# Masked multi-head self-attention with residual, computed over the kept tokens

A Trainium2 kernel in Tile, and a series of changes to it. Each change is traced through the code, then its result is given.

The kernel ranks the kept tokens of each batch from the mask, gathers their rows of `x` from a DRAM copy with indirect DMAs on the Pool queue, and computes attention among those rows, while `mean_last` fills the row of the other tokens from a mean over all tokens. `late(n)` walks 32 pairs of a batch and two heads, each in 5 slots. In a slot `scores` serves the current pair and `weigh` the current or the preceding one, while tasks from `todo`, sorted by rank, search, gather, collect and finish neighbouring batches. The output projection of most batches is built from seven half-size products whose sums pass through `sides` and `joined` tiles into `od`; `load_rows`, `fetch` and `finish_blocks` add those rows to `x` and turn them back. Every SBUF or PSUM tile takes a slot of its tag at its first write, and the waits between engines and DMAs follow from tracked accesses to the tiles, apart from the manual dependency in `pass_gate`.

## The inputs

The reference program's inputs, by name, type and shape:

~~~text
x: float32 [8, 512, 1024]
cond_2048: float32 [8, 1024]
L0_cond_Wq: float32 [512, 512]
L0_cond_Wo: float32 [512, 512]
~~~

## The kernel

This version passes the check below. Parts that the changes do not touch are left out, as marked.

~~~python
import math
from collections import defaultdict, deque
from contextlib import ExitStack
import concourse.bass as bass
import concourse.tile as tile
from concourse import mybir
from concourse.masks import make_identity
from concourse._compat import with_exitstack
F32 = mybir.dt.float32
I32 = mybir.dt.int32
AF = mybir.ActivationFunctionType
ALU = mybir.AluOpType
AX = mybir.AxisListType
PSUM = bass.MemoryType.PSUM
DRAM = bass.MemoryType.DRAM
NH = 8
NEG = -1e30
BIG = 3.0e38
Q = 32
SHORT = 536
LONG = 576
TINY = 1e-26
@with_exitstack
def attention_of_all_tokens(ctx, tc, x, mask, out, ident, wqT, woT):
    nc = tc.nc
    B, D, T = x.shape
    P = 128
    DK = D // NH
    SCALE = 1.0 / math.sqrt(DK)
    ND = D // P
    NT = T // P
    NB = 512
    NN = T // NB
    G = NB // P
    A = P // Q
    sb = ctx.enter_context(tc.tile_pool(name="gsb", bufs=2))
    ps = ctx.enter_context(tc.tile_pool(name="gps", bufs=2, space=PSUM))
    dr = ctx.enter_context(tc.tile_pool(name="gdr", bufs=2, space=DRAM))
    def bank(name):
        return ps.tile([P, NB], F32, tag="t", name=name, bufs=4)
    xs, cqs, ncs, npens = {}, {}, {}, {}
    def load_batch(b):
        xs[b] = []
        for c in range(ND):
            xt = sb.tile([P, T], F32, tag="x", name=f"x_{b}_{c}", bufs=ND)
            nc.sync.dma_start(xt, x[b, c * P : (c + 1) * P, :])
            xs[b].append(xt)
    def load_mask(b):
        cq = sb.tile([P, NT], F32, tag="cq", name=f"cq_{b}")
        with nc.allow_non_contiguous_dma(reason="a column of the mask"):
            nc.sync.dma_start(cq, mask[b].rearrange("(t p) -> p t", p=P))
        n = sb.tile([P, NB], F32, tag="nc", name=f"nc_{b}")
# ... lines 53 to 58 left out
        npen = sb.tile([P, T], F32, tag="npen", name=f"npen_{b}")
# ... lines 60 to 63 left out
    def prep_tasks(b, pr):
        nm = f"{b}_{pr}"
        qT = sb.tile([P, T], F32, tag="qT", name=f"qT_{nm}", bufs=1)
        def project(n):
# ... lines 68 to 80 left out
            for h in range(2):
                rows = slice(h * DK, (h + 1) * DK)
                q2 = sb.tile([P, T], F32, tag="q2", name=f"q2_{nm}_{h}", bufs=3)
# ... lines 84 to 86 left out
                k2 = sb.tile([P, NB], F32, tag="k2", name=f"k2_{nm}_{h}", bufs=3)
                nc.gpsimd.tensor_tensor(k2, q2[:, 0:NB], ncs[b], ALU.mult)
                q2s[b, pr, h], k2s[b, pr, h] = q2, k2
        def values():
            v = sb.tile([P, T], F32, tag="v", name=f"v_{nm}", bufs=1)
            nc.vector.transpose(
                v.rearrange("p (j b) -> p b j", j=Q), qT.rearrange("p (b j) -> p b j", j=Q)
            )
            vds[b, pr] = dr.tile([P, T], F32, tag="vd", name=f"vd_{nm}", bufs=3)
            nc.sync.dma_start(vds[b, pr], v)
        return [lambda n=n: project(n) for n in range(NN)] + [values]
    vds = {}
    def spread(b, pr, h):
        if (b, pr) not in vds:
            return
        v4 = sb.tile([P, DK, T // Q], F32, tag="v4", name=f"v4_{b}_{pr}_{h}", bufs=2)
        for a in range(A):
            nc.sync.dma_start(
                v4[a * Q : (a + 1) * Q, :, :].rearrange("i (d j) b -> i d (j b)", d=2),
                vds[b, pr][h * DK : (h + 1) * DK, :].rearrange("(d i) n -> i d n", i=Q),
            )
        v4s[b, pr, h] = v4
    es, rs, sums, ris, tes, rbs, cTs, avs = {}, {}, {}, {}, {}, {}, {}, {}
    def scores(u):
# ... lines 111 to 113 left out
        s = ps.tile([P, T], F32, tag="s", name=f"s_{nm}")
# ... lines 115 to 123 left out
        if c == 0:
            sums[b, pr, h] = sb.tile([P, NT], F32, tag="sum", name=f"sum_{nm}")
            rs[b, pr, h] = sb.tile([P, T // Q, NT, Q], F32, tag="r", name=f"r_{nm}")
        e = sb.tile([P, T], F32, tag="e", name=f"e_{nm}", bufs=3)
        least = sb.tile([P, 1], F32, tag="least", name=f"least_{nm}", bufs=4)
# ... lines 129 to 134 left out
        es[u] = e
    def turn(u):
        b, pr, h, c = u
        nc.vector.transpose(
            rs[b, pr, h][:, :, c, :], es.pop(u).rearrange("p (b j) -> p b j", j=Q)
        )
    def invert(head):
        ris[head] = sb.tile([P, NT], F32, tag="ri", name="ri_%d_%d_%d" % head)
        nc.vector.reciprocal(ris[head], sums.pop(head))
    def shares(head):
# ... lines 145 to 149 left out
        rt = sb.tile([NT, P], F32, tag="rt", name=f"rt_{nm}")
        nc.scalar.copy(rt, pt[:NT, :P])
        row = dr.tile([NT, P], F32, tag="row", name=f"row_{nm}")
        nc.sync.dma_start(row, rt)
        if h == 0:
            rbs[b, pr] = sb.tile([P, T], F32, tag="rb", name=f"rb_{nm}", bufs=1)
# ... lines 156 to 159 left out
    def attend(head, part):
# ... lines 161 to 180 left out
        if h == 0:
            tes[b, pr] = [
                sb.tile([P, NT, A, Q], F32, tag=f"te{m}", name=f"te{m}_{nm}", bufs=1)
                for m in range(2)
            ]
            cTs[b, pr] = [
                sb.tile([P, NB], F32, tag="cT", name=f"cT_{nm}_{n}", bufs=10) for n in range(NN)
# ... lines 188 to 207 left out
    def output(b, ec, n):
        nm = f"{b}_{ec}_{n}"
        cols = slice(n * NB, (n + 1) * NB)
        xr = sb.tile([P, NB], F32, tag="xr", name=f"xr_{nm}")
# ... lines 212 to 221 left out
        o = sb.tile([P, NB], F32, tag="o", name=f"o_{nm}")
# ... lines 223 to 270 left out
def attention_of_kept_tokens(ctx, tc, x, mask, wq, wo, out, ident, wqT, woT, verdict, flag):
    nc = tc.nc
    B, D, T = x.shape
    P = 128
    DK = D // NH
    SCALE = 1.0 / math.sqrt(DK)
    ND = D // P
    NT = T // P
    NB = 512
    NN = T // NB
    G = NB // P
    A = P // Q
    NQ = 4
    NC = -(-LONG // P)
    LAST = NC - 1
    LP = LAST * P
    W = NC * P
    assert LP < SHORT < LONG == LP + DK and DK == P // 2
    NK = KH = END = 0
    sizes, places = [], []
    heads = [slice(h * DK, (h + 1) * DK) for h in range(2)]
    def fit_to(n):
        nonlocal NK, KH, END
        NK, KH, END = n, n // 2, n - LP
        assert max(Q, END) in (Q, DK)
        sizes[:] = [P] * LAST + [END]
        places[:] = [slice(END + c * P, END + (c + 1) * P) for c in range(LAST)] + [slice(0, END)]
    sb = ctx.enter_context(tc.tile_pool(name="fsb", bufs=2))
    ps = ctx.enter_context(tc.tile_pool(name="fps", bufs=2, space=PSUM))
    dr = ctx.enter_context(tc.tile_pool(name="fdr", bufs=2, space=DRAM))
    keep = ctx.enter_context(tc.tile_pool(name="keep", bufs=1))
    quadrant = keep.tile([P, A], F32, name="quadrant")
    within = keep.tile([P, Q], F32, name="within")
    key = keep.tile([P, NC], F32, name="key")
    kept = keep.tile([P, B], F32, name="kept")
    origin = keep.tile([P, B, NT], I32, name="origin")
    placed = keep.tile([P, B, NT], F32, name="placed")
    block_origin = keep.tile([P, NT], I32, name="block_origin")
    pads = keep.tile([P, B, NC], F32, name="pads")
    pens = keep.tile([P, B, NC], F32, name="pens")
    blanks = keep.tile([P, B, NC], F32, name="blanks")
    low = keep.tile([P, 2, LAST], F32, name="low")
    lowest = keep.tile([P, DK], F32, name="lowest")
    sums = [keep.tile([P, 2, NC], F32, name=f"sums_{i}") for i in range(2)]
    ris = [keep.tile([P, Q], F32, name=f"ris_{i}") for i in range(2)]
    homes = [keep.tile([B * NT, P], F32, name=f"home_{i}") for i in range(2)]
    seen = {}
    ranks = dr.tile([B * NT, P], F32, name="ranks", bufs=1)
    rows_of_x = [dr.tile([T + 1, D], F32, name=f"xd_{b}", bufs=1) for b in range(B)]
    def bank(name, tag="t"):
        return ps.tile([P, NB], F32, tag=tag, name=name, bufs=2)
# ... lines 322 to 324 left out
    def load_piece(b, r, d, queue=None):
        if r == 0 and d == 0:
            xs[b] = []
        if d == 0:
            xs[b].append(sb.tile([P, ND, NB], F32, tag="x", name=f"x_{b}_{r}", bufs=NN))
        rows = x[b, d * P : (d + 1) * P, r * NB : (r + 1) * NB]
        (queue or nc.sync).dma_start(xs[b][r][:, d, :], rows)
    def turn_first(i):
        n = T // NQ
        if i == 0:
            seen["xt"] = sb.tile([P, D // Q, T // A], F32, tag="whole", name="xt_0", bufs=1)
# ... lines 336 to 342 left out
        for a in range(A):
            rows = rows_of_x[0][:T, a * P : (a + 1) * P]
            to = rows.rearrange("(a k t) c -> a t k c", a=A, t=Q)[i]
            (nc.sync, nc.gpsimd)[a % 2].dma_start(to, xt[a * Q : (a + 1) * Q, :, :])
    def turn(b, i):
        n = T // NQ
        r, at = divmod(i * n, NB)
        xt = sb.tile([P, n // Q, P], F32, tag="xt", name=f"xt_{b}_{i}", bufs=2)
# ... lines 351 to 354 left out
        def store():
            for a in range(A):
                rows = rows_of_x[b][:T, a * P : (a + 1) * P]
                if b < B - 1:
                    to = rows.rearrange("(k a t) c -> a t k c", a=A, t=Q)[i]
                else:
                    to = rows.rearrange("(a k t) c -> a t k c", a=A, t=Q)[i]
                nc.sync.dma_start(to, xt[a * Q : (a + 1) * Q, :, :])
        stores[1].append(store)
    def end_rows(b, queue=None):
        (queue or nc.gpsimd).dma_start(
            rows_of_x[b][T, :].rearrange("(a f) -> a f", a=Q), seen["zero"]
        )
    def add_features(b, i):
        r, d = divmod(i, ND)
        if i == 0:
            xbars[b] = (sb if b else keep).tile([P, ND, NN], F32, tag=f"xbar_{min(b, 1)}", name=f"xbar_{b}")
        junk = sb.tile([P, NB], F32, tag="junka", name=f"junka_{b}_{i}", bufs=1)
        nc.scalar.activation(junk, xs[b][r][:, d, :], AF.Copy, accum_out=xbars[b][:, d, r : r + 1])
    def mean_of(b):
        total = sb.tile([P, ND], F32, tag="total", name=f"total_{b}")
        nc.vector.tensor_tensor(total, xbars[b][:, :, 0], xbars[b][:, :, 1], ALU.add)
        xmeans[b] = sb.tile([P, ND, A], F32, tag="mean", name=f"mean_{b}")
        nc.vector.tensor_tensor(
            xmeans[b],
            total.unsqueeze(2).to_broadcast([P, ND, A]),
            quadrant.unsqueeze(1).to_broadcast([P, ND, A]),
            ALU.mult,
        )
    def place_ranks(b):
        rank = sb.tile([P, T], F32, tag="rank", name=f"rank_{b}", bufs=1)
        found = sb.tile([P, NC], F32, tag="found", name=f"found_{b}")
        if b:
            source = sb.tile([P, NC], I32, tag="source", name=f"source_{b}")
        else:
            source = keep.tile([P, NC], I32, name="source_0")
        searches[b] = rank, found, source
    def load_ranks(b, queue=None):
        place_ranks(b)
        (queue or nc.sync).dma_start(
            searches[b][0],
            ranks[b * NT : (b + 1) * NT, :].rearrange("c p -> (c p)").partition_broadcast(P),
        )
    def search(b, i):
        rank, found, source = searches[b]
        junk = sb.tile([P, T], F32, tag="junk", name=f"junk_{b}_{i}", bufs=1)
        col = slice(i, i + 1)
        n = T - i * P
        nc.vector.tensor_scalar(
            junk[:, :n], rank[:, i * P :], key[:, col], 0.0, ALU.is_le, ALU.add, accum_out=found[:, col]
        )
        nc.vector.tensor_scalar(source[:, col], found[:, col], float(i * P), None, ALU.add)
    def gather(b, i):
        n = sizes[i]
        if i == 0:
            xins[b] = []
        xin = sb.tile([P, D], F32, tag="xin", name=f"xin_{b}_{i}", bufs=NC)
        nc.gpsimd.indirect_dma_start(
            out=xin[:n, :],
            out_offset=None,
            in_=rows_of_x[b],
            in_offset=bass.IndirectOffsetOnAxis(ap=searches[b][2][:n, i : i + 1], axis=0),
        )
        xins[b].append(xin)
    def collect(b, i, tag="t", copy=None):
        n = sizes[i]
        xin = xins[b][i]
        pt = bank(f"xc_{b}_{i}", tag)
        for d in range(ND):
            nc.tensor.transpose(
                pt[:, d * n : (d + 1) * n], xin[:n, d * P : (d + 1) * P], ident[:n, :n]
            )
        (copy or nc.vector.tensor_copy)(
            xcs[b][:, :, i * P : i * P + n],
            pt[:, : ND * n].rearrange("p (d n) -> p d n", d=ND),
        )
    def put_mean(b):
        xcs[b] = sb.tile([P, ND, NK + 1], F32, tag="xc", name=f"xc_{b}", bufs=2)
        pm = bank(f"mean_{b}")
        for d in range(ND):
            nc.tensor.matmul(
                pm[d * Q : (d + 1) * Q, :A], within, xmeans[b][:, d, :], start=True, stop=True
            )
        nc.vector.tensor_scalar(xcs[b][:, :, NK], pm[:, :A], 1.0 / T, None, ALU.mult)
    qTs, qms, vs, tops, biases, shares = {}, {}, {}, {}, {}, {}
    pqs = {}
    def place_queries(pair, tag="t"):
        b, pr = pair
        span = max(Q, END)
        n = NK + -(-(W - NK) // span) * span
        qTs[pair] = sb.tile([P, n], F32, tag="qT", name=f"qT_{b}_{pr}", bufs=2)
        pqs[pair] = [bank(f"pq_{b}_{pr}_{hf}", tag) for hf in range(2)]
# ... lines 447 to 460 left out
    def project(pair, cross, tag="t"):
        b, pr = pair
        if not cross:
            place_queries(pair, tag)
        for d in range(ND):
            for r in range(2):
                rows = slice(r * DK, (r + 1) * DK)
                hf = r ^ cross
                n = KH + hf
                for h in range(2):
                    at = pr * P + h * DK
                    mm = nc.tensor.matmul(
                        pqs[pair][hf][heads[h], :n],
                        wqT[rows, d, at : at + DK],
                        xcs[b][rows, d, hf * KH : hf * KH + n],
                        start=(not cross and d == 0),
                        stop=(cross == 1 and d == ND - 1),
                    )
                    if cross:
# ... lines 480 to 482 left out
    def take_queries(pair):
        b, pr = pair
        qT = qTs[pair]
        lo, hi = pqs.pop(pair)
        note(nc.scalar.copy(qT[:, :KH], lo[:, :KH]))
        nc.vector.tensor_copy(qT[:, KH:NK], hi[:, :KH])
        span = max(Q, END)
# ... lines 490 to 493 left out
        qms[pair] = sb.tile([P, 1], F32, tag="qm", name=f"qm_{b}_{pr}", bufs=4)
        nc.vector.tensor_copy(qms[pair], hi[:, KH : KH + 1])
    def turn_values(pair):
        nm = "%d_%d" % pair
        qT = qTs[pair]
        v = vs[pair] = sb.tile([P, NC, P], F32, tag="v", name=f"v_{nm}", bufs=2)
# ... lines 500 to 518 left out
    def square(pair):
        sq = sb.tile([P, NC, P], F32, tag="sq", name="sq_%d_%d" % pair, bufs=1)
        nc.scalar.activation(sq, vs[pair], AF.Square)
        return sq
    def top_of(pair, sq):
        nm = "%d_%d" % pair
        lengths = sb.tile([P, 2 * NC], F32, tag="len", name=f"len_{nm}")
        nc.vector.tensor_reduce(
            lengths,
            sq.rearrange("p c (h d) -> p (c h) d", h=2),
            axis=AX.X,
            op=ALU.add,
        )
        tops[pair] = sb.tile([P, 1], F32, tag="top", name=f"top_{nm}")
        nc.vector.tensor_reduce(tops[pair], lengths, axis=AX.X, op=ALU.max)
    def bias_of(pair):
# ... lines 535 to 548 left out
        m = sb.tile([P, 3], F32, tag="m", name=f"m_{nm}")
# ... lines 550 to 553 left out
        biases[pair] = sb.tile([P, NC], F32, tag="bias", name=f"bias_{nm}")
        nc.vector.tensor_scalar(biases[pair], pens[:, b, :], m, None, ALU.add)
    def blank_share(pair):
        b, pr = pair
        nm = f"{b}_{pr}"
        share = sb.tile([P, NC], F32, tag="share", name=f"share_{nm}")
        nc.scalar.activation(share, biases[pair], AF.Exp)
        nc.vector.tensor_tensor(share, share, blanks[:, b, :], ALU.mult)
        nc.vector.tensor_tensor(share, pads[:, b, :], share, ALU.subtract)
        shares[pair] = share
# ... lines 564 to 566 left out
    behind = mybir.DependencyInfo(mybir.DependencyClass.Sync, mybir.DependencyReason.DATA)
    def note(read):
        reader[0] = reader[0] or read.ins.name
    def open_slot():
        gate[0] = reader[0] or reader[1]
        reader[0] = None
    def pass_gate(mm):
        if gate[0]:
            tc.add_manual_dep(mm.ins, gate[0], behind, reason="other row tiles' banks")
            gate[0] = None
    def scores(pair, c):
        qT, nm = qTs[pair], "%d_%d_%d" % (*pair, c)
        acc = sums[pair[1] % 2]
        if c < LAST:
            e = sb.tile([P, 2, 2, KH], F32, tag="e", name=f"e_{nm}", bufs=4)
            s = [ps.tile([P, 2, NB], F32, tag="s", name=f"s_{nm}_{h}") for h in range(2)]
# ... lines 583 to 595 left out
        else:
            e = sb.tile([P, 2, KH], F32, tag="el", name=f"el_{nm}")
            s = ps.tile([P, 2, NB], F32, tag="s", name=f"s_{nm}")
# ... lines 599 to 639 left out
    def weigh_behind(pair, before, c):
        cross = c in (2, 4)
        if c == 0:
            if before:
                weigh(before, LAST - 1, cross)
                weigh(before, LAST, cross)
            return
        if c > 1:
            weigh(pair, c - 2, cross)
        weigh(pair, c - 1, cross)
    def place_contexts(pair):
        b, pr = pair
        half = (b, pr // 2)
        if pr % 2 == 0:
            n = LP + max(Q, END)
            halves[half] = sb.tile([P, 2, n], F32, tag="cT", name="cT_%d_%d" % half, bufs=ND)
        cTs[pair] = halves[half][:, pr % 2, :]
        return cTs[pair]
    def end_values(pair):
        cT = place_contexts(pair)
        for hf, av in enumerate(avs.pop(pair)):
            read = nc.scalar.copy(cT[:, hf * KH : (hf + 1) * KH], av[:, :KH])
        note(read)
    def end_values_last(pair):
        cT = place_contexts(pair)
        for hf, av in enumerate(avs.pop(pair)):
            if hf:
                sum_last(pair)
            cols = slice(hf * KH, (hf + 1) * KH)
            nc.vector.tensor_tensor(cT[:, cols], av[:, :KH], rbs[pair][:, cols], ALU.mult)
        mean_last(pair)
    def mean_last(pair):
        cT = cTs[pair]
        n = cT.shape[1] - NK + 1
        nc.vector.tensor_copy(cT[:, NK - 1 :], qms.pop(pair).to_broadcast([P, n]))
    def spread(pair, inv):
        rb = rbs[pair] = sb.tile([P, W], F32, tag="rb", name="rb_%d_%d" % pair)
# ... lines 677 to 700 left out
    def invert(pair):
        b, pr = pair
        inverses(pair)
        ri = ris[pr % 2]
        rt = sb.tile([P, Q], F32, tag="rt", name=f"rt_{b}_{pr}")
        nc.vector.transpose(rt, ri)
        row = dr.tile([2, NC, A, Q], F32, tag="row", name=f"row_{b}_{pr}")
        for a in range(A):
            nc.gpsimd.dma_start(
                row[:, :, a, :].rearrange("h c j -> (h c) j"), rt[a * Q : a * Q + 2 * NC, :]
            )
        inverted[pair] = row
    def load_inverses(pair):
        b, pr = pair
        row = inverted.pop(pair)
        rb = sb.tile([P, W], F32, tag="rb", name=f"rb_{b}_{pr}")
        for h in range(2):
            nc.sync.dma_start(
                rb[h * DK : (h + 1) * DK, :],
                row[h].rearrange("c a j -> (c a j)").partition_broadcast(DK),
            )
        rbs[pair] = rb
    def sum_last(pair):
        rb = rbs[pair]
        end = rb[:, LP : LP + DK]
        nc.vector.tensor_tensor(end, end, rb[:, LP + DK : W], ALU.add)
        nc.vector.tensor_tensor(lowest, lowest, end, ALU.min)
        nc.vector.tensor_scalar(end, end, TINY, None, ALU.max)
        nc.vector.reciprocal(end, end)
    def contexts(pair):
        sum_last(pair)
        cT, rb = cTs[pair], rbs.pop(pair)
        nc.vector.tensor_tensor(cT[:, :NK], cT[:, :NK], rb[:, :NK], ALU.mult)
        mean_last(pair)
    ods, gs, wholes, pos, inverted = {}, {}, {}, {}, {}
    def place_outputs(b):
        if b not in ods:
            ods[b] = dr.tile([NK, D], F32, tag="od", name=f"od_{b}")
        return ods[b]
    def output(b, i, k=0, of=1):
# ... lines 741 to 743 left out
        if k == 0:
            pos[b, i] = sb.tile([P, D], F32, tag="oc", name=f"oc_{b}_{i}", bufs=ND)
        oc = pos[b, i]
        cols = slice(k * w // of, (k + 1) * w // of)
        po = bank(f"po_{b}_{i}_{k}")
        for pr in range(ND):
            for j in range(parts):
                nc.tensor.matmul(
                    po[j * n : (j + 1) * n, cols],
                    cTs[b, pr][:, i * P : i * P + n],
                    woT[:, pr, j * w + cols.start : j * w + cols.stop],
                    start=(pr == 0),
                    stop=(pr == ND - 1),
                )
        note(nc.scalar.copy(oc[:, cols], po[:, cols]))
        if k + 1 < of:
            return
        od = place_outputs(b)
        for j in range(parts):
            nc.gpsimd.dma_start(od[places[i], j * w : (j + 1) * w], oc[j * n : j * n + sizes[i], :w])
    def mix_weights(k):
        m = 2 * P
        at = lambda i, j: woT[:, 2 * i : 2 * i + 2, j * m : (j + 1) * m]
        mix = [weights["mix"][:, d, :].rearrange("p (k e) -> p k e", k=2) for d in range(ND)]
        a, c = ((at(0, 1), at(0, 0)), (at(1, 1), mix[0]), (at(1, 1), at(0, 1)), (at(1, 0), mix[1]))[k]
        nc.vector.tensor_tensor(mix[k], a, c, ALU.subtract)
    def quarter(b, i, j):
        return halves[b, j][:, :, i * 2 * P : (i + 1) * 2 * P]
    def mix_contexts(b, k):
        if k == 3:
            mixes[b, 3] = mixes[b, 1]
        else:
            mixes[b, k] = sb.tile([P, 2, 2 * P], F32, tag="mix", name=f"mix_{b}_{k}")
        op = ALU.add if k == 0 else ALU.subtract
        a, c = (
            lambda: (quarter(b, 1, 0), quarter(b, 1, 1)),
# ... lines 780 to 784 left out
    def half_product(b, k):
# ... lines 786 to 797 left out
        right = (at(0, 0), at(1, 0), at(1, 1), mix[3], mix[0], mix[1], mix[2])[k - 1]
        po = bank(f"ph_{b}_{k}")
        for t in range(2):
            for i in range(2):
                nc.tensor.matmul(
                    po[:, t * m : (t + 1) * m],
                    left[:, i, t * P : (t + 1) * P],
                    right[:, i, :],
# ... lines 806 to 808 left out
        if k == 1:
            sides[b, 1] = sb.tile([P, D], F32, tag="oc", name=f"side_{b}_1", bufs=ND)
            note(nc.scalar.copy(sides[b, 1], po))
            return
        po = po.rearrange("p (t e) -> p t e", t=2)
        side = lambda j: sides[b, j].rearrange("p (t e) -> p t e", t=2)
        if k in (5, 6):
            sides[b, k] = sb.tile([P, D], F32, tag="oc", name=f"side_{b}_{k}", bufs=ND)
            note(nc.vector.tensor_tensor(side(k), po, side({6: 1, 5: 6}[k]), ALU.add))
            return
        row, col, other = {2: (0, 0, 1), 7: (1, 1, 5), 4: (1, 0, 6), 3: (0, 1, 5)}[k]
        if k in (2, 7):
            joined[b, row] = sb.tile([P, 2, D], F32, tag="joined", name=f"joined_{b}_{row}")
        to = joined[b, row]
        note(
            nc.vector.tensor_tensor(to[:, :, col * m : (col + 1) * m], po, side(other), ALU.add)
        )
        if k == 7:
            nc.vector.tensor_tensor(side(6), po, side(6), ALU.add)
        if k in (3, 4):
            od = place_outputs(b)
            first = places[2 * row].start
            nc.gpsimd.dma_start(
                od[first : first + m, :].rearrange("(t p) e -> p t e", p=P), to
            )
    partials = {}
    def plain(pr):
        return woT[:, pr, :].rearrange("p (a d f) -> p d a f", a=A, d=ND)
    def last_products(b, i, prs, po):
        n = max(Q, sizes[i])
        for pr in prs:
            first, last = pr == prs[0], pr == prs[-1]
            if i < LAST:
                to = po.rearrange("p (d a f) -> p d a f", a=A, d=ND)
                nc.tensor.matmul(
                    to, cTs[b, pr][:, i * P : i * P + n], plain(pr), start=first, stop=last
                )
                continue
            w = D * n // P
            for j in range(P // n):
                nc.tensor.matmul(
                    po[j * n : (j + 1) * n, :w].rearrange("p (d a f) -> p d a f", a=A, f=Q),
                    cTs[b, pr][:, i * P : i * P + n],
                    plain(pr)[:, j * (w // P) : (j + 1) * (w // P)],
# ... lines 853 to 855 left out
    def width(i):
        return D * max(Q, sizes[i]) // P
    def begin_output(b, i):
        po = bank(f"pa_{b}_{i}")
        last_products(b, i, range(ND - 1), po)
        pa = sb.tile([P, D], F32, tag="xin", name=f"pa_{b}_{i}", bufs=NC)
        note(nc.scalar.copy(pa[:, : width(i)], po[:, : width(i)]))
        partials[i] = pa
    def end_output(b, i, tag):
        n, w = max(Q, sizes[i]), width(i)
        od = place_outputs(b)
        po = bank(f"po_{b}_{i}", tag)
        last_products(b, i, [ND - 1], po)
        tag = "oc" if i < LAST else "short"
        oc = sb.tile([P, w], F32, tag=tag, name=f"oc_{b}_{i}", bufs=ND if i < LAST else 1)
        nc.vector.tensor_tensor(oc[:, :w], po[:, :w], partials[i][:, :w], ALU.add)
        if i < LAST:
            nc.sync.dma_start(od[places[i], :], oc)
# ... lines 874 to 878 left out
    def place_blocks():
        for a in range(A):
            for j in range(A):
                nc.gpsimd.tensor_copy(
                    block_origin[a * Q : (a + 1) * Q, j::A],
                    placed[j * Q : (j + 1) * Q, 0, a * (NT // A) : (a + 1) * (NT // A)],
                )
    def in_blocks(t):
        return t.rearrange("(k f) (a n) -> a f k n", f=Q, a=A)
    def load_rows(b, i):
        g = sb.tile([P, D], F32, tag="g", name=f"g_{b}_{i}", bufs=NT)
        if b:
            nc.sync.dma_start(g, rows_of_x[b][i * P : (i + 1) * P, :])
        else:
            rows = rows_of_x[b][:T, :].rearrange("(a n) c -> a n c", a=A)
            for a in range(A):
                nc.sync.dma_start(g[a * Q : (a + 1) * Q, :], rows[a, i * Q : (i + 1) * Q, :])
        gs[b, i] = g
    def finish_blocks(b, i):
        if i == 0:
            wholes[b] = sb.tile([P, D // Q, T // A], F32, tag="whole", name=f"whole_{b}", bufs=1)
        whole = wholes[b]
        nc.vector.transpose(
            whole.rearrange("p (d a) n -> p a d n", a=A)[:, :, :, i * Q : (i + 1) * Q],
            gs.pop((b, i)).rearrange("p (a d f) -> p a d f", a=A, d=ND),
        )
# ... lines 905 to 907 left out
            def store(a):
                nc.sync.dma_start(
                    in_blocks(out[b])[a][:, :, cols], whole[a * Q : (a + 1) * Q, :, cols]
                )
            stores[0].extend(lambda a=a: store(a) for a in range(A))
    def fetch_last(b):
        for i in range(NT):
            tag, bufs = ("xin", NC) if i < NC else ("g", NT)
            g = sb.tile([P, D], F32, tag=tag, name=f"g_{b}_{i}", bufs=bufs)
# ... lines 917 to 924 left out
    def fetch(b, i):
        nc.gpsimd.indirect_dma_start(
            out=gs[b, i],
            out_offset=None,
            in_=ods[b],
            in_offset=bass.IndirectOffsetOnAxis(
                ap=origin[:, b, i : i + 1] if b else block_origin[:, i : i + 1], axis=0
            ),
            compute_op=ALU.add,
        )
# ... lines 935 to 945 left out
    def issue_stores(n=1):
        for store in stores[1]:
            store()
        stores[1] = stores[0][:n]
        stores[0] = stores[0][n:]
    pairs = [(b, pr) for b in range(B) for pr in range(ND)]
    def load_weights(w, nm, queue=None):
        ws = []
        for e in range(ND):
            t = sb.tile([P, D], F32, tag="g", name=f"{nm}_{e}", bufs=NT)
            (queue or nc.sync).dma_start(t, w[e * P : (e + 1) * P, :])
            ws.append(t)
        return ws
    def load_outputs():
        t = weights["mix"] = weights.get("mix") or keep.tile([P, ND, D], F32, name="wo")
        for e in range(ND):
            nc.sync.dma_start(t[:, e, :], wo[e * P : (e + 1) * P, :])
        return [t[:, e, :] for e in range(ND)]
# ... lines 964 to 976 left out
    def turn_outputs(d, tag):
        pt = bank(f"wo_t{d}", tag)
        for e in range(ND):
            nc.tensor.transpose(
                pt[:, e * P : (e + 1) * P], weights["wo"][e][:, d * P : (d + 1) * P], ident
            )
        nc.scalar.copy(
            woT[:, d, :].rearrange("p (a d f) -> p a d f", a=A, d=ND),
            pt.rearrange("p (d a f) -> p a d f", a=A, d=ND),
        )
    def early():
        BC = B * NT
        mrow = keep.tile([BC, P], F32, name="mrow")
# ... lines 990 to 994 left out
        seen["zero"] = keep.tile([Q, D // Q], F32, name="zero")
# ... lines 996 to 998 left out
        ones = keep.tile([P, P], F32, name="ones")
        nc.gpsimd.memset(ones, 1.0)
        upto = keep.tile([P, P], F32, name="upto")
        before = keep.tile([BC, B, NT], F32, name="before")
        same = keep.tile([BC, B], F32, name="same")
        def where(t, src, pattern, op, base, mult):
            nc.gpsimd.affine_select(
                t, src, pattern=pattern, compare_op=op, fill=0.0, base=base, channel_multiplier=mult
            )
# ... lines 1008 to 1023 left out
        totals = keep.tile([BC, 2], F32, name="totals")
        spread = keep.tile([BC, 2, P], F32, name="spread")
        odd = keep.tile([BC, P], F32, name="odd")
# ... lines 1027 to 1033 left out
        mcol = keep.tile([P, BC], F32, name="mcol")
# ... lines 1035 to 1043 left out
        rank = keep.tile([BC, P], F32, name="rank_row")
        nc.scalar.copy(rank, pr[:BC, :P])
        nc.vector.tensor_copy(kept, pk[:, 0:B])
        most = keep.tile([P, 2], F32, name="most")
# ... lines 1048 to 1081 left out
    def load_mixed():
        BC = B * NT
        mids = slice(NT, (B - 1) * NT)
        by_rows = mask.rearrange("b (c p) -> b c p", p=P)
        by_blocks = mask[1 : B - 1].rearrange("b (a c q) -> a b c q", a=A, q=Q)
        mixed = seen["mixed"] = keep.tile([BC, P], F32, tag="mixed", name="mixed")
        nc.sync.dma_start(mixed[:NT, :], by_rows[0])
        nc.sync.dma_start(mixed[(B - 1) * NT :, :], by_rows[B - 1])
        for a in range(A):
            nc.sync.dma_start(mixed[mids, a * Q : (a + 1) * Q], by_blocks[a])
    def turn_mixed():
        BC = B * NT
        mixed, totals, spread, mcol = (seen[k] for k in ("mixed", "totals", "spread", "mcol"))
        pt = bank("mixed_t")
        nc.tensor.transpose(pt[:, :BC], mixed, ident[:BC, :BC])
        nc.scalar.copy(mcol, pt[:, :BC])
        nc.vector.tensor_reduce(totals[:, 0:1], mixed, axis=AX.X, op=ALU.add)
        nc.vector.tensor_copy(spread[:, 0, :], totals[:, 0:1].to_broadcast([BC, P]))
    def rank_mixed():
        BC = B * NT
# ... lines 1102 to 1110 left out
        rank = seen["rank"] = keep.tile([BC, P], F32, tag="mixed_rank", name="mixed_rank")
        note(nc.scalar.copy(rank, pr[:BC, :P]))
        nc.sync.dma_start(ranks, rank)
    def count_blanks():
# ... lines 1115 to 1123 left out
        nc.vector.tensor_scalar(
            blanks[DK:P, :, LAST], blanks[DK:P, :, LAST], float(KH), None, ALU.min
        )
    def place_all():
        BC = B * NT
        mrow, rank = seen["mixed"], seen["rank"]
        home, wrap = homes
        nc.vector.tensor_scalar(home, rank, float(-NK), None, ALU.add)
        nc.vector.tensor_tensor(home, home, mrow, ALU.mult)
        nc.vector.tensor_scalar(home, home, float(NK - 1 + END), None, ALU.add)
        nc.vector.tensor_scalar(wrap, home, float(NK), float(-NK), ALU.is_ge, ALU.mult)
        nc.vector.tensor_tensor(home, home, wrap, ALU.add)
    def turn_places():
        BC = B * NT
        pt = bank("home_t")
        nc.tensor.transpose(pt[:, :BC], homes[0], ident[:BC, :BC])
        nc.vector.tensor_copy(placed, pt[:, :BC].rearrange("p (b c) -> p b c", c=NT))
        nc.vector.tensor_copy(origin, placed)
    def plan():
        todo = defaultdict(list)
        held = {}
        def put(b, pr, c, task, *args, rank=0):
            todo[b, pr, c].append((rank, task, args))
        def squares(pair):
            held[pair] = square(pair)
        def bias_and_share(pair):
            bias_of(pair)
            blank_share(pair)
# ... lines 1152 to 1159 left out
        for n in range(1, B):
            if n == 1:
                turns = [(0, 0, 0), (0, 0, 1), (0, 0, 3), (0, 0, 4)]
                finds = [(0, 1, 0), (0, 1, 3), (0, 1, 3), (0, 1, 4), (0, 2, 0)]
                feats = [None] * (ND + 2) + [(0, 0, 4), (0, 1, 0)]
                takes = finds
                means, mean = (0, 2, 1), (0, 2, 3)
                turned = [(0, 2, 3)] * NC
            else:
                b = n - 2
                if n == 2:
                    loads = [(0, 1, i) for i in range(NC)] + [(0, 2, i) for i in range(3)]
                    turns = [(0, 2, 3), (0, 2, 4), (0, 3, 1), (0, 3, 3)]
                    feats = [(0, 2, 3)] * 2 + [(0, 2, 4)] * 2
                    feats += [(0, 3, 0), (0, 3, 1), (0, 3, 2), (0, 3, 4)]
                else:
                    loads = [(b, 0, i) for i in range(4)]
                    loads += [(b, 1, 0), (b, 1, 2), (b, 1, 4), (b, 2, 0)]
                    turns = [(b, 1, 1), (b, 2, 1), (b, 2, 3), (b, 3, 1)]
                    feats = [(b, 1, 1), (b, 1, 4), (b, 2, 1), (b, 2, 4), (b, 2, 4)]
                    feats += [(b, 3, 1), (b, 3, 4), (b, 3, 4)]
                for i in range(NN * A):
                    put(*loads[i], load_piece, n, i // A, i % A)
                put(b, 2, 0, load_ranks, n)
                finds = takes = [(b + 1, 0, i) for i in range(NC)]
                means, mean = (b + 1, 0, 1), (b + 1, 0, 3)
                turned = [(b + 1, 1, 3)] * 2 + [(b + 1, 2, 3)] * 2 + [(b + 1, 1, 3)]
            for i in range(NQ):
                put(*turns[i], turn, n, i, rank=7.15 if turns[i][2] == LAST - 1 else 1)
            for i in range(NN * ND):
                if feats[i]:
                    put(*feats[i], add_features, n, i, rank=1)
            for i in range(NC):
                put(*finds[i], search, n, i)
                put(*takes[i], gather, n, i, rank=2)
                if i in (0, 2):
                    put(*turned[i], collect, n, i, rank=7)
                else:
                    put(*turned[i], collect, n, i, "t", nc.scalar.copy, rank=7.2)
            put(*means, mean_of, n)
            put(*mean, put_mean, n, rank=6.5)
        for b in range(B - 1):
            nxt = b + 1
            steps = ((1, 2), (6, 5), (7, 4, LAST + P), (3,))
            at = [(nxt, 1), (nxt, 2), (nxt, 3), (nxt + 1, 0)]
            if b == B - 3:
                steps = ((1, 2), (6, 5, LAST + P), (7, 3, 4))
            elif b == B - 2:
                steps = ((1, LAST + P, 2, 6, 5, 7, 3, 4),)
            for i, step in enumerate(steps):
                for k in step:
                    task, k = (output, k - P) if k > P else (half_product, k)
                    put(*at[i], 3, task, b, k, rank=7.1)
                    if b == B - 2 and task is half_product and k == 5:
                        for j in (2, 3):
                            put(*at[i], 3, mix_contexts, b, j, rank=7.1)
            if b < B - 2:
                put(nxt, 1, 3, mix_contexts, b, 0, rank=7.4)
                put(nxt, 1, 3, mix_contexts, b, 1, rank=7.4)
                put(nxt, 3, 2, mix_contexts, b, 2, rank=5.5)
                put(nxt, 3, 2, mix_contexts, b, 3, rank=5.5)
            else:
                for k in range(2):
                    put(nxt, 1, 1 + k, mix_contexts, b, k, rank=5.5)
            if b < B - 3:
                after = [(nxt + 1, i // NC, i % NC) for i in range(4 * NC)]
                firsts, slots = after[3:], after[6:]
                ends = [(2, 0), (2, 3), (2, 3), (2, 4), (3, 0), (3, 3), (3, 3), (3, 3)]
                ends = [(nxt + 1, *at) for at in ends]
            elif b == B - 3:
                firsts = [(nxt, 2 + i // NC, i % NC) for i in range(2, 2 + NT)]
                slots = [(nxt, ND - 1, LAST)] * 2 + [(nxt + 1, 0, i // 2) for i in range(NT - 2)]
                ends = [(0, 3), (0, 3), (1, 0), (1, 0), (1, 3), (1, 3), (1, 3), (1, 3)]
                ends = [(nxt + 1, *at) for at in ends]
            else:
                firsts = [(nxt, 1 + i // NC, i % NC) for i in range(NT)]
                slots = [(2, 1), (2, 1), (2, 2), (2, 3), (2, 4), (3, 0), (3, 0), (3, 1)]
                slots = [(nxt, *at) for at in slots]
                ends = [(nxt, 3, c) for c in (0, 0, 3, 3, 3, 3, 3, 3)]
            for i in range(NT):
                put(*firsts[i], load_rows, b, i, rank=1)
                put(*slots[i], fetch, b, i, rank=3)
            for i, at in enumerate(ends):
                put(*at, finish_blocks, b, i, rank=(2, 2, 2, 7.15, 4.5)[at[2]])
        last = B - 1
        for i in (LAST, 0, 1, 2):
            put(last, 3, 3 + (i == 2), begin_output, last, i, rank=7)
        for k in range(ND):
            put(0, 3, 2 + k // 2, mix_weights, k, rank=7)
        put(0, 0, 1, turn_mixed, rank=7)
        put(0, 0, 3, rank_mixed, rank=3)
        put(0, 0, 4, load_ranks, 1)
# ... lines 1252 to 1257 left out
    def late(n):
        fit_to(n)
        ods.clear()
        begun.clear()
        reader[:] = None, None
        mean_of(0)
        for i in range(NC):
            gather(0, i)
        count_blanks()
        end_rows(1)
        for r in range(NN):
            for d in range(ND):
                load_piece(1, r, d, nc.gpsimd)
        load_mixed()
        put_mean(0)
# ... lines 1273 to 1275 left out
        for i in range(NC):
            if i < ND - 1:
                turn_outputs(i + 1, "av")
            collect(0, i, "t", nc.scalar.copy if i == LAST else None)
        project_first(pairs[0])
        for i in range(ND):
# ... lines 1282 to 1293 left out
        for p in range(len(pairs) - 2):
            settled[p + 1, LAST].append(pairs[p])
        inv = None
        for p, pair in enumerate(pairs):
            b, pr = pair
            before = pairs[p - 1] if p else None
            final = p + 1 == len(pairs)
            for c in range(NC):
                scores(pair, c)
                open_slot()
                if c == 0 and not final:
                    project(pairs[p + 1], int(p == 0))
                weigh_behind(pair, before, c)
                if c == 0 and before:
                    end_values(before)
                    if final:
                        inv = inverses(before)
                    else:
                        invert(before)
                tasks = sorted(todo[b, pr, c], key=lambda t: t[0])
                for rank, task, args in tasks:
                    if rank < 5:
                        task(*args)
                if final and c == 1:
                    spread(before, inv)
                    contexts(before)
# ... lines 1320 to 1324 left out
                issue_stores(1 + (p >= len(pairs) - ND - 1))
                if before in inverted and c == 2:
                    load_inverses(before)
        while stores[0] or stores[1]:
            issue_stores()
        last = pairs[-1]
# ... lines 1331 to 1337 left out
        worst = sb.tile([P, 2], F32, tag="worst", name="worst")
# ... lines 1339 to 1345 left out
        one = sb.tile([1, 1], F32, tag="one", name="one")
# ... lines 1347 to 1354 left out
def turn_all_weights(ctx, tc, weights, ident):
    nc = tc.nc
    P, ND, D = weights[0][1].shape
    sb = ctx.enter_context(tc.tile_pool(name="wsb", bufs=2 * ND))
    ps = ctx.enter_context(tc.tile_pool(name="wps", bufs=2, space=PSUM))
    for k, (w, wT) in enumerate(weights):
        rows = []
        for e in range(ND):
            t = sb.tile([P, D], F32, tag="w", name=f"w_{k}_{e}")
            nc.sync.dma_start(t, w[e * P : (e + 1) * P, :])
            rows.append(t)
        for d in range(ND):
            pt = ps.tile([P, D], F32, tag="wt", name=f"wt_{k}_{d}")
# ... lines 1368 to 1381 left out
):
    nc = tc.nc
    B, D, T = x.shape
    P = 128
    ND = D // P
    const = ctx.enter_context(tc.tile_pool(name="const", bufs=1))
    ident = const.tile([P, P], F32, name="ident")
    wqT = const.tile([P, ND, D], F32, name="wqT")
    woT = const.tile([P, ND, D], F32, name="woT")
    verdict = const.tile([P, 1], I32, name="verdict")
    flag = const.tile([1, 1], I32, name="flag")
# ... lines 1393 to 1410 left out
_INS = ['x', 'cond_2048', 'L0_cond_Wq', 'L0_cond_Wo']
_OUTS = [((8, 512, 1024), 'float32')]
def kernel(**inputs):
# ... lines 1414 to 1420 left out
    for name in _INS:
        a = _np.ascontiguousarray(inputs[name])
        arrays[f"in_{name}_dram"] = a
        args.append(nc.dram_tensor(f"in_{name}_dram", a.shape, _mybir.dt.from_np(a.dtype), kind="ExternalInput").ap())
    for i, (shape, dtype) in enumerate(_OUTS):
        dt = _mybir.dt.from_np(_np.dtype(dtype))
        args.append(nc.dram_tensor(f"out_{i}_dram", shape, dt, kind="ExternalOutput").ap())
# ... lines 1428 to 1433 left out
~~~

## The check

Each version is built for the chip and then run in the instruction-level simulator with its race detector on. The run must end, and the outputs must be finite and agree with the reference within bounds. A version can fail by a data race (a PSUM bank conflict among them), a semaphore race, a deadlock, NaN or inf, wrong values, a read of memory that it has not written, or a refusal by the build. The simulator fills memory that was never written with NaN and refuses most reads of bytes that still belong to an earlier tile. Tile gives a tile its slot at its first write; tiles of one tag take their slots in the order in which the code first writes them, while other ready work may be reordered; a deadlock over slots is found when the kernel is built.

## Change 1, to the kernel above

~~~diff
--- before.py
+++ after.py
@@ -404,6 +404,9 @@
             junk[:, :n], rank[:, i * P :], key[:, col], 0.0, ALU.is_le, ALU.add, accum_out=found[:, col]
         )
         nc.vector.tensor_scalar(source[:, col], found[:, col], float(i * P), None, ALU.add)
+    def wait_for_values(pair):
+        tick = sb.tile([1, 2], F32, tag="tick", name="tick_%d_%d" % pair)
+        nc.gpsimd.tensor_copy(tick, vs[pair][0:1, 0, DK - 1 : DK + 1])
     def gather(b, i):
         n = sizes[i]
         if i == 0:
@@ -816,16 +819,26 @@
             sides[b, k] = sb.tile([P, D], F32, tag="oc", name=f"side_{b}_{k}", bufs=ND)
             note(nc.vector.tensor_tensor(side(k), po, side({6: 1, 5: 6}[k]), ALU.add))
             return
-        row, col, other = {2: (0, 0, 1), 7: (1, 1, 5), 4: (1, 0, 6), 3: (0, 1, 5)}[k]
-        if k in (2, 7):
+        row = int(k in (4, 7))
+        if (b, row) not in joined:
             joined[b, row] = sb.tile([P, 2, D], F32, tag="joined", name=f"joined_{b}_{row}")
         to = joined[b, row]
-        note(
-            nc.vector.tensor_tensor(to[:, :, col * m : (col + 1) * m], po, side(other), ALU.add)
-        )
+        def join(col, other):
+            cols = slice(col * m, (col + 1) * m)
+            note(nc.vector.tensor_tensor(to[:, :, cols], po, side(other), ALU.add))
+        if k in (2, 3):
+            join(k - 2, 1 if k == 2 else 5)
         if k == 7:
+            join(1, 5)
+        if row and (b, 8) in sides:
+            join(0, 6)
+        elif row:
             nc.vector.tensor_tensor(side(6), po, side(6), ALU.add)
-        if k in (3, 4):
+        whole = k == 3 or row and (b, 8) in sides
+        sides[b, 8] = sides.get((b, 8)) or bool(row) or None
+        if sides[b, 8] is None:
+            del sides[b, 8]
+        if whole:
             od = place_outputs(b)
             first = places[2 * row].start
             nc.gpsimd.dma_start(
@@ -1181,11 +1194,13 @@
                 for i in range(NN * A):
                     put(*loads[i], load_piece, n, i // A, i % A)
                 put(b, 2, 0, load_ranks, n)
-                finds = takes = [(b + 1, 0, i) for i in range(NC)]
+                finds = [(b + 1, 0, min(i, 3)) for i in range(NC)]
+                takes = [(b + 1, 0, 0)] + [(b + 1, 0, 3)] * (NC - 1)
+                put(b + 1, 0, 3, wait_for_values, (b + 1, 1), rank=1)
                 means, mean = (b + 1, 0, 1), (b + 1, 0, 3)
                 turned = [(b + 1, 1, 3)] * 2 + [(b + 1, 2, 3)] * 2 + [(b + 1, 1, 3)]
             for i in range(NQ):
-                put(*turns[i], turn, n, i, rank=7.15 if turns[i][2] == LAST - 1 else 1)
+                put(*turns[i], turn, n, i, rank=6.8 if turns[i][2] == LAST - 1 else 1)
             for i in range(NN * ND):
                 if feats[i]:
                     put(*feats[i], add_features, n, i, rank=1)
@@ -1205,7 +1220,7 @@
             if b == B - 3:
                 steps = ((1, 2), (6, 5, LAST + P), (7, 3, 4))
             elif b == B - 2:
-                steps = ((1, LAST + P, 2, 6, 5, 7, 3, 4),)
+                steps = ((1, 2, 6, 5, 4, 7, 3, LAST + P),)
             for i, step in enumerate(steps):
                 for k in step:
                     task, k = (output, k - P) if k > P else (half_product, k)
@@ -1214,8 +1229,8 @@
                         for j in (2, 3):
                             put(*at[i], 3, mix_contexts, b, j, rank=7.1)
             if b < B - 2:
-                put(nxt, 1, 3, mix_contexts, b, 0, rank=7.4)
-                put(nxt, 1, 3, mix_contexts, b, 1, rank=7.4)
+                put(nxt, 1, 3, mix_contexts, b, 0, rank=6.8)
+                put(nxt, 1, 3, mix_contexts, b, 1, rank=6.8)
                 put(nxt, 3, 2, mix_contexts, b, 2, rank=5.5)
                 put(nxt, 3, 2, mix_contexts, b, 3, rank=5.5)
             else:
@@ -1228,8 +1243,8 @@
                 ends = [(nxt + 1, *at) for at in ends]
             elif b == B - 3:
                 firsts = [(nxt, 2 + i // NC, i % NC) for i in range(2, 2 + NT)]
-                slots = [(nxt, ND - 1, LAST)] * 2 + [(nxt + 1, 0, i // 2) for i in range(NT - 2)]
-                ends = [(0, 3), (0, 3), (1, 0), (1, 0), (1, 3), (1, 3), (1, 3), (1, 3)]
+                slots = [(nxt + 1, 0, i // 2) for i in range(NT)]
+                ends = [(1, 0), (1, 0)] + [(1, 3)] * (NT - 2)
                 ends = [(nxt + 1, *at) for at in ends]
             else:
                 firsts = [(nxt, 1 + i // NC, i % NC) for i in range(NT)]
@@ -1240,12 +1255,12 @@
                 put(*firsts[i], load_rows, b, i, rank=1)
                 put(*slots[i], fetch, b, i, rank=3)
             for i, at in enumerate(ends):
-                put(*at, finish_blocks, b, i, rank=(2, 2, 2, 7.15, 4.5)[at[2]])
+                put(*at, finish_blocks, b, i, rank=(2, 2, 2, 6.8, 4.5)[at[2]])
         last = B - 1
         for i in (LAST, 0, 1, 2):
             put(last, 3, 3 + (i == 2), begin_output, last, i, rank=7)
         for k in range(ND):
-            put(0, 3, 2 + k // 2, mix_weights, k, rank=7)
+            put(*((0, 3, 1), (0, 3, 2), (0, 3, 3), (1, 1, 2))[k], mix_weights, k, rank=5.5)
         put(0, 0, 1, turn_mixed, rank=7)
         put(0, 0, 3, rank_mixed, rank=3)
         put(0, 0, 4, load_ranks, 1)
~~~

The change adds a Pool copy from `vs` between gathers, lets half products 4 and 7 run in either order, and moves several planned tasks. Two things are to be checked: whether `joined` and `sides[b, 8]` describe only the current call of `late` whenever `half_product` consults them, and whether each `g` slot that `load_rows` needs can be freed by `finish_blocks` without a cycle.

`late(n)` begins with `fit_to(n)`, `ods.clear()`, `begun.clear()` and a reset of `reader`, and `fit_to` accepts both `SHORT` and `LONG`, which points to one trace per length; the calls themselves are among the lines left out. Those clears cover neither `joined` nor `sides`. In the second call `if (b, row) not in joined:` finds the first call's `joined_0_0` and `joined_0_1`, so the last accesses to both tiles lie in the second call.

Tag `joined` has 2 slots, and these tiles hold both. In the first call product 2 of batch 1 waits to write `joined_1_0`, so bank `ph_1_2` is not released. Product 7 must first write `joined_1_1`, behind it in the tag. The slots are freed only once the second call's accesses to them are done, so none comes free in the first call: the circle is closed. Stale `(b, 8)` keys would also store row 1 at the first of products 4 and 7, but slots are settled at build.

`g` has 8 slots. `finish_blocks` for batch 5 needs its own fetches at (7, 0, 0) to (7, 0, 3) and no batch 6 tile, so that wait runs one way.

Verdict: it deadlocks.

Result: the version deadlocked.

~~~text
DeadlockException: Deadlock detected!
Tile joined_1_0_3095 (needed by I-3096, InstTensorTensor from kernel.py::828) is waiting for a slot of tag 'joined' of pool 'fsb' (bufs=2); all of that tag's slots are held by joined_0_0_2008, joined_0_1_2507.
If the tiles on a line above must be live at the same time, raise bufs= for their tag or give some of them another tag.
  line 1443, in kernel: with _tile.TileContext(nc) as tc:
~~~

## Change 2, to the kernel above

This one passes the check and is taken as given; a later change starts from it.

~~~diff
--- before.py
+++ after.py
@@ -404,6 +404,9 @@
             junk[:, :n], rank[:, i * P :], key[:, col], 0.0, ALU.is_le, ALU.add, accum_out=found[:, col]
         )
         nc.vector.tensor_scalar(source[:, col], found[:, col], float(i * P), None, ALU.add)
+    def wait_for_values(pair):
+        tick = sb.tile([1, 2], F32, tag="tick", name="tick_%d_%d" % pair)
+        nc.gpsimd.tensor_copy(tick, vs[pair][0:1, 0, DK - 1 : DK + 1])
     def gather(b, i):
         n = sizes[i]
         if i == 0:
@@ -1181,7 +1184,9 @@
                 for i in range(NN * A):
                     put(*loads[i], load_piece, n, i // A, i % A)
                 put(b, 2, 0, load_ranks, n)
-                finds = takes = [(b + 1, 0, i) for i in range(NC)]
+                finds = [(b + 1, 0, min(i, 3)) for i in range(NC)]
+                takes = [(b + 1, 0, 0)] + [(b + 1, 0, 3)] * (NC - 1)
+                put(b + 1, 0, 3, wait_for_values, (b + 1, 1), rank=1)
                 means, mean = (b + 1, 0, 1), (b + 1, 0, 3)
                 turned = [(b + 1, 1, 3)] * 2 + [(b + 1, 2, 3)] * 2 + [(b + 1, 1, 3)]
             for i in range(NQ):
@@ -1214,8 +1219,8 @@
                         for j in (2, 3):
                             put(*at[i], 3, mix_contexts, b, j, rank=7.1)
             if b < B - 2:
-                put(nxt, 1, 3, mix_contexts, b, 0, rank=7.4)
-                put(nxt, 1, 3, mix_contexts, b, 1, rank=7.4)
+                put(nxt, 1, 3, mix_contexts, b, 0, rank=6.8)
+                put(nxt, 1, 3, mix_contexts, b, 1, rank=6.8)
                 put(nxt, 3, 2, mix_contexts, b, 2, rank=5.5)
                 put(nxt, 3, 2, mix_contexts, b, 3, rank=5.5)
             else:
@@ -1228,8 +1233,8 @@
                 ends = [(nxt + 1, *at) for at in ends]
             elif b == B - 3:
                 firsts = [(nxt, 2 + i // NC, i % NC) for i in range(2, 2 + NT)]
-                slots = [(nxt, ND - 1, LAST)] * 2 + [(nxt + 1, 0, i // 2) for i in range(NT - 2)]
-                ends = [(0, 3), (0, 3), (1, 0), (1, 0), (1, 3), (1, 3), (1, 3), (1, 3)]
+                slots = [(nxt + 1, 0, i // 2) for i in range(NT)]
+                ends = [(1, 0), (1, 0)] + [(1, 3)] * (NT - 2)
                 ends = [(nxt + 1, *at) for at in ends]
             else:
                 firsts = [(nxt, 1 + i // NC, i % NC) for i in range(NT)]
@@ -1240,12 +1245,12 @@
                 put(*firsts[i], load_rows, b, i, rank=1)
                 put(*slots[i], fetch, b, i, rank=3)
             for i, at in enumerate(ends):
-                put(*at, finish_blocks, b, i, rank=(2, 2, 2, 7.15, 4.5)[at[2]])
+                put(*at, finish_blocks, b, i, rank=(2, 2, 2, 6.8, 4.5)[at[2]])
         last = B - 1
         for i in (LAST, 0, 1, 2):
             put(last, 3, 3 + (i == 2), begin_output, last, i, rank=7)
         for k in range(ND):
-            put(0, 3, 2 + k // 2, mix_weights, k, rank=7)
+            put(*((0, 3, 1), (0, 3, 2), (0, 3, 3), (1, 1, 2))[k], mix_weights, k, rank=5.5)
         put(0, 0, 1, turn_mixed, rank=7)
         put(0, 0, 3, rank_mixed, rank=3)
         put(0, 0, 4, load_ranks, 1)
@@ -1259,6 +1264,8 @@
         fit_to(n)
         ods.clear()
         begun.clear()
+        sides.clear()
+        joined.clear()
         reader[:] = None, None
         mean_of(0)
         for i in range(NC):
~~~

## Change 3, on top of change 2

~~~diff
--- before.py
+++ after.py
@@ -819,16 +819,26 @@
             sides[b, k] = sb.tile([P, D], F32, tag="oc", name=f"side_{b}_{k}", bufs=ND)
             note(nc.vector.tensor_tensor(side(k), po, side({6: 1, 5: 6}[k]), ALU.add))
             return
-        row, col, other = {2: (0, 0, 1), 7: (1, 1, 5), 4: (1, 0, 6), 3: (0, 1, 5)}[k]
-        if k in (2, 7):
+        row = int(k in (4, 7))
+        if (b, row) not in joined:
             joined[b, row] = sb.tile([P, 2, D], F32, tag="joined", name=f"joined_{b}_{row}")
         to = joined[b, row]
-        note(
-            nc.vector.tensor_tensor(to[:, :, col * m : (col + 1) * m], po, side(other), ALU.add)
-        )
+        def join(col, other):
+            cols = slice(col * m, (col + 1) * m)
+            note(nc.vector.tensor_tensor(to[:, :, cols], po, side(other), ALU.add))
+        if k in (2, 3):
+            join(k - 2, 1 if k == 2 else 5)
         if k == 7:
+            join(1, 5)
+        if row and (b, 8) in sides:
+            join(0, 6)
+        elif row:
             nc.vector.tensor_tensor(side(6), po, side(6), ALU.add)
-        if k in (3, 4):
+        whole = k == 3 or row and (b, 8) in sides
+        sides[b, 8] = sides.get((b, 8)) or bool(row) or None
+        if sides[b, 8] is None:
+            del sides[b, 8]
+        if whole:
             od = place_outputs(b)
             first = places[2 * row].start
             nc.gpsimd.dma_start(
@@ -1190,7 +1200,7 @@
                 means, mean = (b + 1, 0, 1), (b + 1, 0, 3)
                 turned = [(b + 1, 1, 3)] * 2 + [(b + 1, 2, 3)] * 2 + [(b + 1, 1, 3)]
             for i in range(NQ):
-                put(*turns[i], turn, n, i, rank=7.15 if turns[i][2] == LAST - 1 else 1)
+                put(*turns[i], turn, n, i, rank=6.8 if turns[i][2] == LAST - 1 else 1)
             for i in range(NN * ND):
                 if feats[i]:
                     put(*feats[i], add_features, n, i, rank=1)
@@ -1210,7 +1220,7 @@
             if b == B - 3:
                 steps = ((1, 2), (6, 5, LAST + P), (7, 3, 4))
             elif b == B - 2:
-                steps = ((1, LAST + P, 2, 6, 5, 7, 3, 4),)
+                steps = ((1, 2, 6, 5, 4, 7, 3, LAST + P),)
             for i, step in enumerate(steps):
                 for k in step:
                     task, k = (output, k - P) if k > P else (half_product, k)
~~~

The change lets half products 4 and 7 run in either order, reorders the steps of batch `B - 2`, and lowers the rank of some turns. Two things are to be checked: whether `sides[b, 8]` marks exactly the second of products 4 and 7 so that each `joined` tile is complete when stored, and whether `side(6)` is read by product 5 before either product adds to it.

`whole = k == 3 or row and (b, 8) in sides` is evaluated ahead of the line that sets `sides[b, 8]`, and `row` is 1 only for products 4 and 7. The first of the two finds no key, adds its bank to `side(6)` and sets the key. The second finds it, runs `join(0, 6)` and stores. Product 7 always runs `join(1, 5)`, so row 1 has both halves in either order. Product 2 leaves `None`, which is deleted; product 3 keeps the key as it is, fills the second half of row 0 and stores. `late` clears `sides` and `joined`, so each call starts without keys.

Product 5 reads `side(6)` in its own `tensor_tensor`. Below `B - 2`, products 6 and 5 are planned at pair (nxt, 2) and product 7 at (nxt, 3). For `B - 2` the step is `(1, 2, 6, 5, 4, 7, 3, LAST + P)`, all rank 7.1 under a stable sort. The addition is therefore traced behind the read, and the tracked accesses keep that order. Products 4 and 7 each enter the sum once.

Verdict: it passes the check.

Result: the version passed the check.

## Change 4, on top of change 3

~~~diff
--- before.py
+++ after.py
@@ -410,7 +410,7 @@
     def gather(b, i):
         n = sizes[i]
         if i == 0:
-            xins[b] = []
+            xins[b] = {}
         xin = sb.tile([P, D], F32, tag="xin", name=f"xin_{b}_{i}", bufs=NC)
         nc.gpsimd.indirect_dma_start(
             out=xin[:n, :],
@@ -418,7 +418,7 @@
             in_=rows_of_x[b],
             in_offset=bass.IndirectOffsetOnAxis(ap=searches[b][2][:n, i : i + 1], axis=0),
         )
-        xins[b].append(xin)
+        xins[b][i] = xin
     def collect(b, i, tag="t", copy=None):
         n = sizes[i]
         xin = xins[b][i]
@@ -1205,7 +1205,7 @@
                 if feats[i]:
                     put(*feats[i], add_features, n, i, rank=1)
             for i in range(NC):
-                put(*finds[i], search, n, i)
+                put(*finds[i], search, n, i, rank=4.6 if n > 1 and finds[i][2] == LAST else 0)
                 put(*takes[i], gather, n, i, rank=2)
                 if i in (0, 2):
                     put(*turned[i], collect, n, i, rank=7)
@@ -1238,7 +1238,9 @@
                     put(nxt, 1, 1 + k, mix_contexts, b, k, rank=5.5)
             if b < B - 3:
                 after = [(nxt + 1, i // NC, i % NC) for i in range(4 * NC)]
-                firsts, slots = after[3:], after[6:]
+                firsts = after[3:]
+                slots = [(1, 3)] * 3 + [(2, 0)] + [(2, 3)] * 3 + [(3, 0)]
+                slots = [(nxt + 1, *at) for at in slots]
                 ends = [(2, 0), (2, 3), (2, 3), (2, 4), (3, 0), (3, 3), (3, 3), (3, 3)]
                 ends = [(nxt + 1, *at) for at in ends]
             elif b == B - 3:
~~~

The change keys `xins` by index, gives a later rank to searches of later batches planned at `LAST`, and moves the fetches of the earlier batches. Two things are to be checked: whether each moved `fetch` falls after its `load_rows` and before its `finish_blocks`, and whether every `search` still writes its column of `source` before the matching `gather` reads it.

For batches below `B - 3`, slots here lie in batch `nxt + 1`. Indices 0 to 2 load at (0, 3), (0, 4), (1, 0), fetch at (1, 3) and finish at (2, 0), (2, 3), (2, 3). Index 3 has (1, 1), (2, 0), (2, 4). Indices 4 to 6 load at (1, 2), (1, 3), (1, 4), fetch at (2, 3) and finish at (3, 0), (3, 3), (3, 3). Index 7 has (2, 0), (3, 0), (3, 3). Each fetch lies strictly between. The Trainium skill (DMA: Bandwidth & Descriptors) says that queues do not order two DMAs; here both touch `gs[b, i]`, so a completion wait is placed.

For `n > 1` the version it starts from plans searches at (n - 1, 0, `min(i, 3)`), and `LAST` is 4, so 4.6 is never taken. Every search has rank 0 and every gather rank 2. Gather 0 shares search 0's slot, and the others sit at (0, 3), no earlier than their searches. For `n == 1` both share a slot. Gather 0 creates the dictionary, and `collect` reads `xins[b][i]`.

Verdict: it passes the check.

Result: the version passed the check.
